# A change to a kernel

A Trainium2 kernel in Tile. Each change is traced through the code before it is run; then its result is given, and at the end why.

## The kernel

This version passes the check below. Lines that stand in the diff are not repeated here, as marked.

~~~python
import math
from contextlib import ExitStack
import concourse.bass as bass
import concourse.tile as tile
from concourse import mybir
from concourse.masks import make_identity
from concourse._compat import with_exitstack
FP = mybir.dt.float32
AF = mybir.ActivationFunctionType
ALU = mybir.AluOpType
AX = mybir.AxisListType
# ... lines 12 to 17 stand in the diff
    tc: tile.TileContext,
    x: bass.AP,
    enc: bass.AP,
    mask: bass.AP,
    wq_w: bass.AP,
    wq_b: bass.AP,
    wk_w: bass.AP,
    wk_b: bass.AP,
    wv_w: bass.AP,
    wv_b: bass.AP,
    wo_w: bass.AP,
    wo_b: bass.AP,
    wf_re: bass.AP,
    wf_im: bass.AP,
    ffn_b: bass.AP,
    dft_cos: bass.AP,
    dft_sin: bass.AP,
    out: bass.AP,
):
    nc = tc.nc
    B, S, D = x.shape
    K = enc.shape[1]
    DH = 32
    H = D // DH
    NC = D // P
    NR = P // DH
    HH = H // 2
    TG = 4
    GQ = TG * P
    assert K == P and S % GQ == 0 and NC == 4 and NR == 4
# ... lines 48 to 54 stand in the diff
        tc.tile_pool(name="ps_sc", bufs=2, space=bass.MemoryType.PSUM)
    )
    ps_tp = ctx.enter_context(
        tc.tile_pool(name="ps_tp", bufs=2, space=bass.MemoryType.PSUM)
    )
# ... lines 60 to 131 stand in the diff
            nc.tensor.transpose(ps[:, c, :], src[:, c * P : (c + 1) * P], ident)
        if eng is nc.scalar:
# ... lines 134 to 265 stand in the diff
        ]
        for g in range(NC):
            for r in range(NR):
# ... lines 269 to 318 stand in the diff
                h = g * NR + r
# ... lines 320 to 408 stand in the diff
    "mask_Bx1xSxS2_fk0",
    "L0_xattn_wq_w",
    "L0_xattn_wq_b",
    "L0_xattn_wk_w",
    "L0_xattn_wk_b",
    "L0_xattn_wv_w",
    "L0_xattn_wv_b",
    "L0_xattn_wo_w",
    "L0_xattn_wo_b",
    "L0_ffn_w_freq_real",
    "L0_ffn_w_freq_imag",
    "L0_ffn_bias",
]
def kernel(**inputs):
    import numpy as np
    import concourse.bacc as bacc
    from concourse.bass_utils import run_bass_kernel_spmd
    arrays = {f"in_{n}_dram": np.ascontiguousarray(inputs[n]) for n in _INS}
    d = arrays["in_x_dram"].shape[-1]
    turn = np.arange(d)
    angle = 2.0 * np.pi * (np.outer(turn, turn) % d) / d
    arrays["dft_cos_dram"] = np.cos(angle).astype(np.float32)
    arrays["dft_sin_dram"] = np.sin(angle).astype(np.float32)
    nc = bacc.Bacc("TRN2", target_bir_lowering=False, num_devices=1)
    args = [
        nc.dram_tensor(n, a.shape, mybir.dt.from_np(a.dtype), kind="ExternalInput").ap()
        for n, a in arrays.items()
    ]
    shape = arrays["in_x_dram"].shape
    args.append(nc.dram_tensor("out_0_dram", shape, FP, kind="ExternalOutput").ap())
    with tile.TileContext(nc) as tc:
        kernel_body(tc, *args)
    r = run_bass_kernel_spmd(nc, [arrays], core_ids=[0])
    return r.results[0]["out_0_dram"]
~~~

## The check

Each version is built for the chip and then run in the instruction-level simulator with its race detector on. The run must end, and the outputs must be finite and agree with the reference within bounds. A version can fail by a data race, a semaphore race, a deadlock, NaN or inf, wrong values, a read of memory that it has not written, or a refusal by the build. The simulator fills memory that was never written with NaN and refuses most reads of bytes that still belong to an earlier tile. Tile gives a tile its slot at its first write; tiles of one tag take their slots in the order in which the code first writes them, while other ready work may be reordered; a deadlock over slots is found when the kernel is built.

## Change 1, to the kernel above

~~~diff
--- before.py
+++ after.py
@@ -12,6 +12,7 @@
 P = 128
 LN_EPS = 1e-5
 MASKED = -1e9
+UNIT = -MASKED
 @with_exitstack
 def kernel_body(
     ctx: ExitStack,
@@ -48,7 +49,6 @@
     SCALE = 1.0 / math.sqrt(DH)
     const = ctx.enter_context(tc.tile_pool(name="const", bufs=1))
     big = ctx.enter_context(tc.tile_pool(name="big", bufs=1))
-    xp = ctx.enter_context(tc.tile_pool(name="xp", bufs=13))
     work = ctx.enter_context(tc.tile_pool(name="work", bufs=2))
     small = ctx.enter_context(tc.tile_pool(name="small", bufs=4))
     ps_sc = ctx.enter_context(
@@ -60,72 +60,74 @@
     ps_mm = ctx.enter_context(
         tc.tile_pool(name="ps_mm", bufs=2, space=bass.MemoryType.PSUM)
     )
+    HD = D // 2
+    HC = NC // 2
     def big_tile(tag, bufs, name):
         return big.tile([P, NC, D], FP, tag=tag, bufs=bufs, name=name)
-    def load_matrix(t, src, eng):
-        eng.dma_start(t, src.rearrange("(c p) n -> p c n", p=P))
-        return t
-    def load_const(src, name, eng):
-        t = const.tile([P, NC, D], FP, tag=name, name=name)
-        return load_matrix(t, src, eng)
-    def load_columns(src, name):
-        t = const.tile([P, NC], FP, tag=name, name=name)
-        nc.scalar.dma_start(t, src.rearrange("(c p) -> p c", p=P))
-        return t
-    def load_rows(src, name):
-        t = const.tile([P, D], FP, tag=name, name=name)
-        nc.scalar.dma_start(t, src.partition_broadcast(P))
-        return t
-    ident = const.tile([P, P], FP, tag="ident", name="ident")
+    def chunks(rows):
+        return rows.rearrange("(c p) n -> p c n", p=P)
+    def const_tile(shape, name):
+        return const.tile(shape, FP, tag=name, name=name)
+    ident = const_tile([P, P], "ident")
     make_identity(nc, ident)
-    flip = const.tile([P, P], FP, tag="flip", name="flip")
+    ctx.enter_context(tc.manual_schedule())
+    flip = const_tile([P, P], "flip")
     nc.vector.tensor_copy(flip, ident[:, P - 1 :: -1])
-    power = const.tile([P, 2 * TG], FP, tag="power", name="power")
+    power = const_tile([P, TG], "power")
     nc.vector.memset(power, -0.5)
-    enc_sb = []
-    for b in range(B):
-        e = work.tile([P, D], FP, tag="norm", name=f"enc_{b}")
-        nc.sync.dma_start(e, enc[b])
-        enc_sb.append(e)
-    wk = load_matrix(big_tile("qT", 2, "wk"), wk_w, nc.scalar)
-    wv = load_matrix(big_tile("qT", 2, "wv"), wv_w, nc.scalar)
-    bk = load_columns(wk_b, "bk")
-    bq = load_columns(wq_b, "bq")
-    bv = load_rows(wv_b, "bv")
+    wr = big_tile("x", 4, "wr")
+    wi = big_tile("x", 4, "wi")
+    row0 = work.tile([1, 2, D], FP, tag="w", bufs=5, name="row0")
     def load_group(i):
         b, q0 = divmod(i * GQ, S)
-        xs, ms = [], []
+        xs = big_tile("x", 4, f"x_{i}")
         for t in range(TG):
-            xt = xp.tile([P, D], FP, tag="x", name=f"x_{i}_{t}")
-            nc.sync.dma_start(xt, x[b, q0 + t * P : q0 + (t + 1) * P, :])
-            xs.append(xt)
+            nc.sync.dma_start(xs[:, t, :], x[b, q0 + t * P : q0 + (t + 1) * P, :])
+        return b, q0, xs
+    def load_mask(i):
+        b, q0 = divmod(i * GQ, S)
         mt = work.tile([P, TG, K], FP, tag="mask", name=f"mask_{i}")
         nc.sync.dma_start(
             mt, mask[b, 0, q0 : q0 + GQ, :].rearrange("(t p) k -> p t k", p=P)
         )
-        return b, q0, xs, mt
-    loaded = load_group(0)
-    wq = load_const(wq_w, "wq", nc.sync)
-    HD = D // 2
-    HC = NC // 2
-    def chunks(rows):
-        return rows.rearrange("(c p) n -> p c n", p=P)
-    def load_halves(name, src, eng):
-        t = big_tile("pt", 6, name)
-        eng.dma_start(t[:, :HC, :], chunks(src[1 : HD + 1, :]))
-        eng.dma_start(t[:, HC:, :], chunks(src[HD:, :]))
-        return t
-    wr = load_halves("wr", wf_re, nc.scalar)
-    dft = big_tile("pt", 6, "dft")
-    nc.sync.dma_start(dft[:, :HC, :], chunks(dft_cos[HD:, :]))
-    wi = load_halves("wi", wf_im, nc.sync)
-    nc.sync.dma_start(dft[:, HC:, :], chunks(dft_sin[HD:, :]))
-    row0 = const.tile([1, 2, D], FP, tag="row0", name="row0")
+        return mt
+    groups = {}
+    masks = {}
+    enc_sb = []
+    for b in range(B):
+        e = work.tile([P, D], FP, tag="norm", bufs=3, name=f"enc_{b}")
+        nc.sync.dma_start(e, enc[b])
+        enc_sb.append(e)
+    wk = big_tile("qT", 2, "wk")
+    nc.scalar.dma_start(wk, chunks(wk_w))
+    bk = const_tile([P, NC], "bk")
+    nc.scalar.dma_start(bk, wk_b.rearrange("(c p) -> p c", p=P))
+    bq = const_tile([P, NC], "bq")
+    nc.scalar.dma_start(bq, wq_b.rearrange("(c p) -> p c", p=P))
+    groups[0] = load_group(0)
+    wq = const_tile([P, NC, D], "wq")
+    nc.scalar.dma_start(wq, chunks(wq_w))
+    masks[0] = load_mask(0)
+    wv = big_tile("qT", 2, "wv")
+    nc.scalar.dma_start(wv, chunks(wv_w))
+    bv = const_tile([P, D], "bv")
+    nc.scalar.dma_start(bv, wv_b.partition_broadcast(P))
+    groups[1] = load_group(1)
+    nc.scalar.dma_start(wr[:, :HC, :], chunks(wf_re[1 : HD + 1, :]))
+    nc.sync.dma_start(wi[:, :HC, :], chunks(wf_im[1 : HD + 1, :]))
+    nc.scalar.dma_start(wr[:, HC:, :], chunks(wf_re[HD:, :]))
+    nc.sync.dma_start(wi[:, HC:, :], chunks(wf_im[HD:, :]))
     nc.scalar.dma_start(row0[:, 0, :], wf_re[0:1, :])
     nc.scalar.dma_start(row0[:, 1, :], wf_im[0:1, :])
-    wo = load_const(wo_w, "wo", nc.scalar)
-    bo = load_rows(wo_b, "bo")
-    bf = load_rows(ffn_b, "bf")
+    dft = big_tile("pt", 5, "dft")
+    nc.sync.dma_start(dft[:, :HC, :], chunks(dft_cos[HD:, :]))
+    nc.scalar.dma_start(dft[:, HC:, :], chunks(dft_sin[HD:, :]))
+    wo = const_tile([P, NC, D], "wo")
+    nc.sync.dma_start(wo, chunks(wo_w))
+    bo = const_tile([P, D], "bo")
+    nc.scalar.dma_start(bo, wo_b.partition_broadcast(P))
+    bf = const_tile([P, D], "bf")
+    nc.scalar.dma_start(bf, ffn_b.partition_broadcast(P))
     def transpose_rows(dst, src, name, eng):
         ps = ps_tp.tile([P, NC, P], FP, tag="tp", name=f"tp_{name}")
         for c in range(NC):
@@ -134,132 +136,71 @@
             nc.scalar.copy(dst, ps)
         else:
             eng.tensor_copy(dst, ps)
-    def statistics(xs, mv, at, name):
-        for t in range(TG):
-            st = small.tile([P, 6], FP, tag="st", name=f"st_{name}_{t}")
-            nc.vector.bn_stats(st, xs[t])
-            nc.vector.bn_aggr(mv[:, at + t, :], st)
-    def inverse_deviations(rstd, mv, first, end):
-        r = rstd[:, first:end]
-        nc.gpsimd.tensor_scalar(r, mv[:, first:end, 1], LN_EPS, None, ALU.add)
-        nc.gpsimd.tensor_tensor(r, r, power[:, first:end], ALU.pow)
-    def normalized(xt, mv, rstd, at, name):
-        n = work.tile([P, D], FP, tag="norm", name=f"norm_{name}")
-        nc.vector.tensor_scalar(
-            n, xt, mv[:, at, 0:1], rstd[:, at : at + 1], ALU.subtract, ALU.mult
-        )
-        return n
-    encT = const.tile([P, NC, B * K], FP, tag="encT", name="encT")
-    for b in range(B):
-        transpose_rows(
-            encT[:, :, b * K : (b + 1) * K], enc_sb[b], f"enc_{b}", nc.vector
-        )
-    kT = const.tile([P, NC, B * K], FP, tag="kT", name="kT")
-    for g in range(NC):
-        ps = ps_mm.tile([P, D], FP, tag="mm", name=f"k_{g}")
+    def chain(name, lhs, rhs, width=D):
+        ps = ps_mm.tile([P, D], FP, tag="mm", name=name)
         for c in range(NC):
             nc.tensor.matmul(
-                ps[:, : B * K],
-                wk[:, c, g * P : (g + 1) * P],
-                encT[:, c, :],
-                start=(c == 0),
-                stop=(c == NC - 1),
-            )
+                ps[:, :width], lhs(c), rhs(c), start=(c == 0), stop=(c == NC - 1)
+            )
+        return ps[:, :width]
+    def statistics(xt, mv, name):
+        st = small.tile([P, 6], FP, tag="st", name=f"st_{name}")
+        nc.vector.bn_stats(st, xt)
+        nc.vector.bn_aggr(mv, st)
+    def inverse_deviations(rstd, var):
+        nc.gpsimd.tensor_scalar(rstd, var, LN_EPS, None, ALU.add)
+        nc.gpsimd.tensor_tensor(rstd, rstd, power[:, : rstd.shape[1]], ALU.pow)
+    def normalize(dst, src, mv, rstd):
         nc.vector.tensor_scalar(
-            kT[:, g, :], ps[:, : B * K], bk[:, g : g + 1], SCALE, ALU.add, ALU.mult
+            dst, src, mv[:, 0:1], rstd, ALU.subtract, ALU.mult
         )
-    v = const.tile([P, B, D], FP, tag="v", name="v")
-    for b in range(B):
-        ps = ps_mm.tile([P, D], FP, tag="mm", name=f"v_{b}")
-        for c in range(NC):
-            nc.tensor.matmul(
-                ps,
-                encT[:, c, b * K : (b + 1) * K],
-                wv[:, c, :],
-                start=(c == 0),
-                stop=(c == NC - 1),
-            )
-        nc.vector.tensor_tensor(v[:, b, :], ps, bv, ALU.add)
-    m_ffn = const.tile([P, NC, D], FP, tag="m_ffn", name="m_ffn")
-    def ffn_matrix():
-        nc.vector.memset(dft[0:1, HC, :], 1.0)
-        folded = []
-        for name, t, other, sign in (("wr", wr, 1, -1.0), ("wi", wi, 0, 1.0)):
-            f = big_tile("pt", 6, f"rows_{name}")
-            for c in range(HC):
-                low = ps_mm.tile([P, D], FP, tag="mm", name=f"low_{name}_{c}")
-                nc.tensor.matmul(low, flip, t[:, HC - 1 - c, :], start=True, stop=True)
-                high = t[:, HC + c, :]
-                nc.vector.tensor_tensor(f[:, c, :], low, high, ALU.add)
-                nc.vector.tensor_tensor(f[:, HC + c, :], high, low, ALU.subtract)
-            nc.scalar.copy(f[0:1, 0, :], t[0:1, HC, :])
-            nc.scalar.mul(f[0:1, HC, :], row0[:, other, :], sign)
-            folded.append(f)
-        fr, fi = folded
-        cols = big.tile([P, 4, HC, HD], FP, tag="pt", bufs=6, name="cols")
-        up, down = slice(HD + 1, D), slice(HD - 1, 0, -1)
-        rp, rm, ip, im = fr[:, :HC, :], fr[:, HC:, :], fi[:, :HC, :], fi[:, HC:, :]
-        for k, (x1, x2, op, first) in enumerate(
-            (
-                (rp[:, :, up], rp[:, :, down], ALU.add, rp[:, :, HD : HD + 1]),
-                (im[:, :, up], im[:, :, down], ALU.add, im[:, :, HD : HD + 1]),
-                (ip[:, :, down], ip[:, :, up], ALU.subtract, rp[:, :, 0:1]),
-                (rm[:, :, up], rm[:, :, down], ALU.subtract, im[:, :, 0:1]),
-            )
-        ):
-            nc.vector.tensor_tensor(cols[:, k, :, 1:], x1, x2, op)
-            nc.scalar.copy(cols[:, k, :, 0:1], first)
-        half = big.tile([P, 2, HC, D], FP, tag="pt", bufs=6, name="half")
-        for what in range(2):
-            for g in range(HC):
-                ps = ps_mm.tile([P, D], FP, tag="mm", name=f"half_{what}_{g}")
-                for i in range(NC):
-                    nc.tensor.matmul(
-                        ps,
-                        cols[:, 2 * what + i // HC, i % HC, g * P : (g + 1) * P],
-                        dft[:, i, :],
-                        start=(i == 0),
-                        stop=(i == NC - 1),
-                    )
-                nc.scalar.copy(half[:, what, g, :], ps)
-        for g in range(NC):
-            ps = ps_mm.tile([P, D], FP, tag="mm", name=f"m_{g}")
-            for i in range(NC):
-                nc.tensor.matmul(
-                    ps,
-                    half[:, i // HC, i % HC, g * P : (g + 1) * P],
-                    dft[:, i, :],
-                    start=(i == 0),
-                    stop=(i == NC - 1),
-                )
-            nc.scalar.mul(m_ffn[:, g, :], ps, 1.0 / D)
-    def relative(i, xs):
-        rel = []
+    rels, stats, xnTs, qTs = {}, {}, {}, {}
+    def relative(i):
+        xs = groups[i][2]
+        rels[i] = []
         for t in range(TG):
-            d = work.tile([P, D], FP, tag="rel", bufs=5, name=f"rel_{i}_{t}")
-            nc.vector.tensor_scalar(d, xs[t], xs[t][:, 0:1], None, ALU.subtract)
-            nc.gpsimd.tensor_tensor(xs[t], xs[t], bo, ALU.add)
-            rel.append(d)
-        return rel
-    def queries(i, rel, mv, rstd, at):
-        xnT = big_tile("xnT", 1, f"xnT_{i}")
+            d = work.tile([P, D], FP, tag="rel", bufs=4, name=f"rel_{i}_{t}")
+            nc.gpsimd.tensor_scalar(d, xs[:, t, :], xs[:, t, 0:1], None, ALU.subtract)
+            rels[i].append(d)
+    def query_statistics(i):
+        mv = small.tile([P, TG, 2], FP, tag="mv", name=f"mv_{i}")
+        rstd = small.tile([P, TG], FP, tag="rstd", name=f"rstd_{i}")
+        stats[i] = mv, rstd
         for t in range(TG):
-            n = normalized(rel[t], mv, rstd, at + t, f"a{i}_{t}")
-            transpose_rows(xnT[:, :, t * P : (t + 1) * P], n, f"a{i}_{t}", nc.vector)
-        qT = big_tile("qT", 2, f"qT_{i}")
-        for g in range(NC):
-            ps = ps_mm.tile([P, GQ], FP, tag="mm", name=f"q_{i}_{g}")
-            for c in range(NC):
-                nc.tensor.matmul(
-                    ps,
-                    wq[:, c, g * P : (g + 1) * P],
-                    xnT[:, c, :],
-                    start=(c == 0),
-                    stop=(c == NC - 1),
-                )
-            nc.vector.tensor_scalar(qT[:, g, :], ps, bq[:, g : g + 1], None, ALU.add)
-        return qT
-    def probabilities(i, t, b, qT, mt):
+            statistics(rels[i][t], mv[:, t, :], f"a{i}_{t}")
+        inverse_deviations(rstd, mv[:, :, 1])
+    def query_norm(i, t):
+        mv, rstd = stats[i]
+        normalize(rels[i][t], rels[i][t], mv[:, t, :], rstd[:, t : t + 1])
+    def query_transposes(i):
+        xnTs[i] = big_tile("xnT", 1, f"xnT_{i}")
+        for t in range(TG):
+            transpose_rows(
+                xnTs[i][:, :, t * P : (t + 1) * P], rels[i][t], f"a{i}_{t}", nc.scalar
+            )
+    class Queries:
+        def __init__(self, i, g):
+            self.i, self.g = i, g
+        def pe(self):
+            i, g = self.i, self.g
+            if g == 0:
+                qTs[i] = big_tile("qT", 2, f"qT_{i}")
+            self.ps = chain(
+                f"q_{i}_{g}",
+                lambda c: wq[:, c, g * P : (g + 1) * P],
+                lambda c: xnTs[i][:, c, :],
+            )
+        def evict(self):
+            nc.scalar.activation(
+                qTs[self.i][:, self.g, :],
+                self.ps,
+                AF.Identity,
+                bias=bq[:, self.g : self.g + 1],
+            )
+        on_vector = False
+    weights = {}
+    def scores(i, t):
+        b = groups[i][0]
         sc = [
             ps_sc.tile([P, 2, NC, K], FP, tag="sc", name=f"sc_{i}_{t}_{hf}")
             for hf in range(2)
@@ -269,50 +210,63 @@
                 rows = slice(r * DH, (r + 1) * DH)
                 nc.tensor.matmul(
                     sc[r // 2][:, r % 2, g, :],
-                    qT[rows, g, t * P : (t + 1) * P],
+                    qTs[i][rows, g, t * P : (t + 1) * P],
                     kT[rows, g, b * K : (b + 1) * K],
                     start=True,
                     stop=True,
                 )
-        mrow = mt[:, t, :].unsqueeze(1).to_broadcast([P, HH, K])
-        ws = []
-        for hf in range(2):
-            n = f"{i}_{t}_{hf}"
-            w = work.tile([P, HH, K], FP, tag="w", bufs=5, name=f"w_{n}")
+        return sc
+    class Softmax:
+        def __init__(self, i, t, hf, sc):
+            self.n = f"{i}_{t}_{hf}"
+            self.sc = sc
+            self.mrow = masks[i][:, t, :].unsqueeze(1).to_broadcast([P, HH, K])
+        def masked(self):
+            self.w = work.tile([P, HH, K], FP, tag="w", bufs=5, name=f"w_{self.n}")
             nc.vector.tensor_tensor(
-                w, sc[hf].rearrange("p r g k -> p (r g) k"), mrow, ALU.mult
-            )
-            low = work.tile([P, HH, K], FP, tag="low", name=f"low_{n}")
-            nc.vector.tensor_scalar(low, w, 0.0, MASKED, ALU.is_equal, ALU.mult)
-            nc.vector.tensor_tensor(w, w, low, ALU.add)
-            nmax = small.tile([P, HH], FP, tag="nmax", name=f"nmax_{n}")
-            nc.vector.tensor_reduce(nmax, w, AX.X, ALU.max, negate=True)
-            den = small.tile([P, HH], FP, tag="den", name=f"den_{n}")
+                self.w, self.sc.rearrange("p r g k -> p (r g) k"), self.mrow, ALU.mult
+            )
+        def maxima(self):
+            w = self.w
+            nc.vector.scalar_tensor_tensor(w, w, 0.0, w, ALU.is_equal, ALU.subtract)
+            self.nmax = small.tile([P, HH], FP, tag="nmax", name=f"nmax_{self.n}")
+            nc.vector.tensor_reduce(self.nmax, w, AX.X, ALU.min)
+            nc.vector.tensor_scalar(self.nmax, self.nmax, UNIT, None, ALU.mult)
+        def exponentials(self):
+            w = self.w
+            self.den = small.tile([P, HH], FP, tag="den", name=f"den_{self.n}")
             for h in range(HH):
                 nc.scalar.activation(
                     w[:, h, :],
                     w[:, h, :],
                     AF.Exp,
-                    bias=nmax[:, h : h + 1],
-                    accum_out=den[:, h : h + 1],
+                    bias=self.nmax[:, h : h + 1],
+                    scale=-UNIT,
+                    accum_out=self.den[:, h : h + 1],
                 )
-            rden = small.tile([P, HH], FP, tag="rden", name=f"rden_{n}")
-            nc.vector.reciprocal(rden, den)
+        def divided(self):
+            w = self.w
+            rden = small.tile([P, HH], FP, tag="rden", name=f"rden_{self.n}")
+            nc.vector.reciprocal(rden, self.den)
             nc.gpsimd.tensor_tensor(
                 w, w, rden.unsqueeze(2).to_broadcast([P, HH, K]), ALU.mult
             )
-            ws.append(w)
-        return ws
-    def transposed_weights(i, t, ws, pts):
+    pts = {}
+    def transposed_weights(i, t):
+        if t == 0:
+            pts[i] = [big_tile("pt", 5, f"pt_{i}_{g}") for g in range(NC)]
+        ws = weights.pop((i, t))
         for g in range(NC):
             ps = ps_tp.tile([P, NR, P], FP, tag="tp", name=f"tpw_{i}_{t}_{g}")
             for r in range(NR):
                 nc.tensor.transpose(
-                    ps[:, r, :], ws[r // 2][:, (r % 2) * NC + g, :], ident
+                    ps[:, r, :], ws[r // 2].w[:, (r % 2) * NC + g, :], ident
                 )
-            nc.scalar.copy(pts[g][:, :, t * P : (t + 1) * P], ps)
-    def context(i, b, pts):
-        cT = big_tile("cT", 1, f"cT_{i}")
+            nc.scalar.copy(pts[i][g][:, :, t * P : (t + 1) * P], ps)
+    cTs = {}
+    def context(i):
+        b = groups[i][0]
+        cT = cTs[i] = big_tile("cT", 1, f"cT_{i}")
         for g in range(NC):
             ps = ps_mm.tile([P, GQ], FP, tag="mm", name=f"c_{i}_{g}")
             for r in range(NR):
@@ -320,89 +274,339 @@
                 nc.tensor.matmul(
                     ps[r * DH : (r + 1) * DH, :],
                     v[:, b, h * DH : (h + 1) * DH],
-                    pts[g][:, r, :],
+                    pts[i][g][:, r, :],
                     start=True,
                     stop=True,
                 )
             nc.scalar.copy(cT[:, g, :], ps)
-        return cT
-    def project(i, xs, cT):
+    def output_bias(i):
+        xs = groups[i][2]
         for t in range(TG):
-            ps = ps_mm.tile([P, D], FP, tag="mm", name=f"o_{i}_{t}")
-            for g in range(NC):
+            nc.gpsimd.tensor_tensor(xs[:, t, :], xs[:, t, :], bo, ALU.add)
+    fstats = {}
+    class Project:
+        def __init__(self, i, t):
+            self.i, self.t = i, t
+        def pe(self):
+            i, t = self.i, self.t
+            self.ps = chain(
+                f"o_{i}_{t}",
+                lambda c: cTs[i][:, c, t * P : (t + 1) * P],
+                lambda c: wo[:, c, :],
+            )
+        def evict(self):
+            xt = groups[self.i][2][:, self.t, :]
+            nc.vector.tensor_tensor(xt, self.ps, xt, ALU.add)
+            n = f"f{self.i}_{self.t}"
+            mv = small.tile([P, 2], FP, tag="mvf", name=f"mv_{n}")
+            rstd = small.tile([P, 1], FP, tag="rstdf", name=f"rstd_{n}")
+            statistics(xt, mv, n)
+            inverse_deviations(rstd, mv[:, 1:2])
+            fstats[self.i, self.t] = mv, rstd
+        on_vector = True
+    norms, nTs = {}, {}
+    def ffn_norm(i, t):
+        xt = groups[i][2][:, t, :]
+        mv, rstd = fstats.pop((i, t))
+        n = work.tile([P, D], FP, tag="norm", bufs=3, name=f"norm_f{i}_{t}")
+        normalize(n, xt, mv, rstd)
+        nc.gpsimd.tensor_tensor(xt, xt, bf, ALU.add)
+        norms[i, t] = n
+    def ffn_transposes(i, t):
+        nTs[i, t] = work.tile([P, NC, P], FP, tag="nT", name=f"nT_{i}_{t}")
+        transpose_rows(nTs[i, t], norms.pop((i, t)), f"f{i}_{t}", nc.scalar)
+    class Ffn:
+        def __init__(self, i, t):
+            self.i, self.t = i, t
+        def pe(self):
+            nT = nTs.pop((self.i, self.t))
+            self.ps = chain(
+                f"y_{self.i}_{self.t}",
+                lambda c: nT[:, c, :],
+                lambda c: m_ffn[:, c, :],
+            )
+        def evict(self):
+            b, q0, xs = groups[self.i]
+            xt = xs[:, self.t, :]
+            nc.vector.tensor_tensor(xt, self.ps, xt, ALU.add)
+            nc.sync.dma_start(
+                out[b, q0 + self.t * P : q0 + (self.t + 1) * P, :], xt
+            )
+        on_vector = True
+    encT = work.tile([P, NC, B * K], FP, tag="w", bufs=5, name="encT")
+    kT = const_tile([P, NC, B * K], "kT")
+    v = const_tile([P, B, D], "v")
+    def keys():
+        for b in range(B):
+            transpose_rows(
+                encT[:, :, b * K : (b + 1) * K], enc_sb[b], f"enc_{b}", nc.scalar
+            )
+        for g in range(NC):
+            ps = chain(
+                f"k_{g}",
+                lambda c: wk[:, c, g * P : (g + 1) * P],
+                lambda c: encT[:, c, :],
+                B * K,
+            )
+            nc.vector.tensor_scalar(
+                kT[:, g, :], ps, bk[:, g : g + 1], SCALE / UNIT, ALU.add, ALU.mult
+            )
+    class Values:
+        def __init__(self, b):
+            self.b = b
+        def pe(self):
+            self.ps = chain(
+                f"v_{self.b}",
+                lambda c: encT[:, c, self.b * K : (self.b + 1) * K],
+                lambda c: wv[:, c, :],
+            )
+        def evict(self):
+            nc.vector.tensor_tensor(v[:, self.b, :], self.ps, bv, ALU.add)
+        on_vector = True
+    m_ffn = const_tile([P, NC, D], "m_ffn")
+    half = big_tile("pt", 5, "half")
+    cols = big.tile([P, 4, HC, HD], FP, tag="cT", bufs=1, name="cols")
+    class FoldRows:
+        def __init__(self, name, t, other, sign):
+            self.name, self.t, self.other, self.sign = name, t, other, sign
+        def pe(self):
+            self.low = []
+            for c in range(HC):
+                low = ps_mm.tile([P, D], FP, tag="mm", name=f"low_{self.name}_{c}")
                 nc.tensor.matmul(
-                    ps,
-                    cT[:, g, t * P : (t + 1) * P],
-                    wo[:, g, :],
-                    start=(g == 0),
-                    stop=(g == NC - 1),
+                    low, flip, self.t[:, HC - 1 - c, :], start=True, stop=True
                 )
-            nc.vector.tensor_tensor(xs[t], ps, xs[t], ALU.add)
-    def ffn(i, t, b, q0, xt, mv, rstd):
-        n = normalized(xt, mv, rstd, t, f"f{i}_{t}")
-        nc.gpsimd.tensor_tensor(xt, xt, bf, ALU.add)
-        nT = work.tile([P, NC, P], FP, tag="nT", name=f"nT_{i}_{t}")
-        transpose_rows(nT, n, f"f{i}_{t}", nc.scalar)
-        ps = ps_mm.tile([P, D], FP, tag="mm", name=f"y_{i}_{t}")
-        for c in range(NC):
-            nc.tensor.matmul(
-                ps, nT[:, c, :], m_ffn[:, c, :], start=(c == 0), stop=(c == NC - 1)
-            )
-        nc.vector.tensor_tensor(xt, ps, xt, ALU.add)
-        nc.sync.dma_start(out[b, q0 + t * P : q0 + (t + 1) * P, :], xt)
-    def norm_tiles(i):
-        mv = small.tile([P, 2 * TG, 2], FP, tag="mv", name=f"mv_{i}")
-        rstd = small.tile([P, 2 * TG], FP, tag="rstd", name=f"rstd_{i}")
-        return mv, rstd
+                self.low.append(low)
+        def evict(self):
+            t = self.t
+            for c in range(HC):
+                nc.vector.tensor_tensor(t[:, c, :], self.low[c], t[:, HC + c, :], ALU.add)
+            nc.vector.tensor_copy(t[0:1, 0, :], t[0:1, HC, :])
+            for c in range(HC):
+                high = t[:, HC + c, :]
+                nc.vector.tensor_tensor(high, high, self.low[c], ALU.subtract)
+            nc.vector.tensor_scalar(
+                t[0:1, HC, :], row0[:, self.other, :], self.sign, None, ALU.mult
+            )
+        on_vector = True
+    def fold_columns():
+        nc.vector.memset(dft[0:1, HC, :], 1.0)
+        up, down = slice(HD + 1, D), slice(HD - 1, 0, -1)
+        rp, rm, ip, im = wr[:, :HC, :], wr[:, HC:, :], wi[:, :HC, :], wi[:, HC:, :]
+        for k, (x1, x2, op, first) in enumerate(
+            (
+                (rp[:, :, up], rp[:, :, down], ALU.add, rp[:, :, HD : HD + 1]),
+                (im[:, :, up], im[:, :, down], ALU.add, im[:, :, HD : HD + 1]),
+                (ip[:, :, down], ip[:, :, up], ALU.subtract, rp[:, :, 0:1]),
+                (rm[:, :, up], rm[:, :, down], ALU.subtract, im[:, :, 0:1]),
+            )
+        ):
+            nc.vector.tensor_tensor(cols[:, k, :, 1:], x1, x2, op)
+            nc.vector.tensor_copy(cols[:, k, :, 0:1], first)
+    class Half:
+        def __init__(self, what, g):
+            self.what, self.g = what, g
+        def pe(self):
+            what, g = self.what, self.g
+            self.ps = chain(
+                f"half_{what}_{g}",
+                lambda i: cols[:, 2 * what + i // HC, i % HC, g * P : (g + 1) * P],
+                lambda i: dft[:, i, :],
+            )
+        def evict(self):
+            nc.scalar.copy(half[:, self.what * HC + self.g, :], self.ps)
+        on_vector = False
+    class FfnMatrix:
+        def __init__(self, g):
+            self.g = g
+        def pe(self):
+            g = self.g
+            self.ps = chain(
+                f"m_{g}",
+                lambda i: half[:, i, g * P : (g + 1) * P],
+                lambda i: dft[:, i, :],
+            )
+        def evict(self):
+            nc.scalar.mul(m_ffn[:, self.g, :], self.ps, 1.0 / D)
+        on_vector = False
+    class Do:
+        def __init__(self, f, *args):
+            self.f, self.args = f, args
+        def pe(self):
+            self.f(*self.args)
+        def evict(self):
+            pass
+        on_vector = False
+    carried = []
+    def run(job, carry=False):
+        job.pe()
+        if carry:
+            carried.append(job)
+        else:
+            job.evict()
+    def slot(tile_of, first, turned, then, gpsimd=(), after_first=(), after_second=()):
+        halves = None
+        if tile_of is not None:
+            i, t = tile_of
+            sc = scores(i, t)
+            halves = [Softmax(i, t, hf, sc[hf]) for hf in range(2)]
+            weights[i, t] = halves
+            halves[0].masked()
+        while carried:
+            carried.pop(0).evict()
+        for f, *args in gpsimd:
+            f(*args)
+        if halves:
+            halves[0].maxima()
+        late = []
+        for job in first:
+            job.pe()
+            if job.on_vector:
+                late.append(job)
+            else:
+                job.evict()
+        if turned is not None:
+            transposed_weights(*turned)
+        if halves:
+            halves[0].exponentials()
+            halves[1].masked()
+        for job in late:
+            job.evict()
+        for f, *args in after_first:
+            f(*args)
+        if halves:
+            halves[1].maxima()
+        chains = [k for k, job in enumerate(then) if not isinstance(job, Do)]
+        split = chains[0] + 1 if chains else 0
+        for job in then[:split]:
+            run(job)
+        for f, *args in after_second:
+            f(*args)
+        if halves:
+            halves[1].exponentials()
+            halves[0].divided()
+        for k, job in enumerate(then[split:], split):
+            run(job, carry=bool(halves) and k == len(then) - 1)
+        if halves:
+            halves[1].divided()
+    relative(0)
+    query_statistics(0)
+    keys()
+    for t in range(TG):
+        query_norm(0, t)
+    query_transposes(0)
+    for g in range(NC):
+        run(Queries(0, g))
+    relative(1)
+    query_statistics(1)
+    for t in range(TG):
+        query_norm(1, t)
     ngroups = B * S // GQ
-    mv, rstd = norm_tiles("first")
-    rel = relative(0, loaded[2])
-    statistics(rel, mv, TG, "a0")
-    inverse_deviations(rstd, mv, TG, 2 * TG)
-    qT = queries(0, rel, mv, rstd, TG)
-    ffn_matrix()
-    prev = None
-    for i in range(ngroups + 1):
-        here = i < ngroups
-        ahead = i + 1 < ngroups
-        if here:
-            b, q0, xs, mt = loaded
-            pts = [big_tile("pt", 6, f"pt_{i}_{g}") for g in range(NC)]
-        if ahead:
-            loaded = load_group(i + 1)
-        mv, rstd = norm_tiles(i)
-        next_qT = None
-        waiting = None
-        for t in range(TG):
-            if here:
-                ws = probabilities(i, t, b, qT, mt)
-            if waiting is not None:
-                transposed_weights(i, t - 1, waiting, pts)
-            waiting = ws if here else None
-            if t == 0:
-                if prev is not None:
-                    pi, pb, pq0, pxs, cT = prev
-                    project(pi, pxs, cT)
-                    statistics(pxs, mv, 0, f"f{pi}")
-                if ahead:
-                    rel = relative(i + 1, loaded[2])
-                    statistics(rel, mv, TG, f"a{i + 1}")
-                if prev is not None or ahead:
-                    inverse_deviations(
-                        rstd,
-                        mv,
-                        0 if prev is not None else TG,
-                        2 * TG if ahead else TG,
-                    )
-            if t == 1 and ahead:
-                next_qT = queries(i + 1, rel, mv, rstd, TG)
-            if t >= 2 and prev is not None:
-                for u in (2 * t - 4, 2 * t - 3):
-                    ffn(pi, u, pb, pq0, pxs[u], mv, rstd)
-        if here:
-            transposed_weights(i, TG - 1, waiting, pts)
-            prev = (i, b, q0, xs, context(i, b, pts))
-        qT = next_qT
+    last = ngroups - 1
+    for i in range(ngroups):
+        p, pp, n, nn = i - 1, i - 2, i + 1, i + 2
+        if nn <= last:
+            groups[nn] = load_group(nn)
+        if n <= last:
+            masks[n] = load_mask(n)
+        q = [Queries(n, g) for g in range(NC)] if n <= last else []
+        o = [Project(p, t) for t in range(TG)] if p >= 0 else []
+        f = [Ffn(p, t) for t in range(TG)] if p >= 0 else []
+        if i == 0:
+            slot(
+                (i, 0),
+                [Values(0)],
+                None,
+                [
+                    Do(query_transposes, 1),
+                    Values(1),
+                    FoldRows("wr", wr, 1, -1.0),
+                    FoldRows("wi", wi, 0, 1.0),
+                    q[0],
+                ],
+            )
+            slot(
+                (i, 1),
+                [q[1]],
+                (i, 0),
+                [q[2], q[3]],
+                gpsimd=[(relative, nn)],
+                after_first=[(fold_columns,)],
+                after_second=[(query_statistics, nn)],
+            )
+            slot(
+                (i, 2),
+                [Half(0, 0)],
+                (i, 1),
+                [Half(0, 1), Half(1, 0), Half(1, 1)],
+                after_second=[(query_norm, nn, 0), (query_norm, nn, 1)],
+            )
+            slot(
+                (i, 3),
+                [FfnMatrix(0)],
+                (i, 2),
+                [
+                    FfnMatrix(1),
+                    FfnMatrix(2),
+                    Do(query_transposes, nn),
+                    FfnMatrix(3),
+                ],
+                after_first=[(query_norm, nn, 2), (query_norm, nn, 3)],
+            )
+            continue
+        slot(
+            (i, 0),
+            [Ffn(pp, 3)] if pp >= 0 else q[:1],
+            (p, 3),
+            (q[:2] if pp >= 0 else q[1:2]) + [Do(context, p)],
+            gpsimd=[(output_bias, p)],
+        )
+        slot(
+            (i, 1),
+            q[2:3],
+            (i, 0),
+            o[:1] + q[3:],
+            gpsimd=[(relative, nn)] if nn <= last else [],
+            after_second=[(query_statistics, nn)] if nn <= last else [],
+        )
+        slot(
+            (i, 2),
+            o[1:2],
+            (i, 1),
+            [o[2], Do(ffn_transposes, p, 0), o[3]],
+            after_first=[(ffn_norm, p, 0)],
+            after_second=[(ffn_norm, p, 1)]
+            + ([(query_norm, nn, 0), (query_norm, nn, 1)] if nn <= last else []),
+        )
+        slot(
+            (i, 3),
+            [f[0], Do(ffn_transposes, p, 1)],
+            (i, 2),
+            [Do(ffn_transposes, p, 2), f[1], Do(ffn_transposes, p, 3)]
+            + ([Do(query_transposes, nn)] if nn <= last else [])
+            + [f[2]],
+            after_first=[(ffn_norm, p, 2)]
+            + ([(query_norm, nn, 2), (query_norm, nn, 3)] if nn <= last else []),
+            after_second=[(ffn_norm, p, 3)],
+        )
+    while carried:
+        carried.pop(0).evict()
+    output_bias(last)
+    run(Ffn(last - 1, 3))
+    transposed_weights(last, 3)
+    context(last)
+    o = [Project(last, t) for t in range(TG)]
+    f = [Ffn(last, t) for t in range(TG)]
+    run(o[0])
+    run(o[1])
+    ffn_norm(last, 0)
+    for t in range(TG):
+        ffn_transposes(last, t)
+        if t + 2 < TG:
+            run(o[t + 2])
+        run(f[t])
+        if t + 1 < TG:
+            ffn_norm(last, t + 1)
 _INS = [
     "x",
     "ctx_1024",
~~~

### Trace

1. The diff in order.
   - Hunk 1 adds `UNIT = -MASKED` = 1e9.
   - Hunk 2 drops pool `xp` (13 bufs).
   - Hunk 3 adds `manual_schedule()` and shrinks `power`. It puts `wr`, `wi` and all groups in `big` tag "x" (4), `row0` in "w" (5), and `dft` in "pt", now 5 slots instead of 6. It reorders the loads.
   - Hunk 4 adds `chain`, folds the mask differently, and splits queries into norm, transposes and `Queries`. "rel" goes to 4 bufs.
   - Hunk 5 adds `Softmax` and creates `pts[i]` inside `transposed_weights`.
   - Hunk 6 adds `Project`, `Ffn`, `encT` in "w", `half` in "pt", `cols` in "cT", in-place `FoldRows`, `carried`, `slot` and the hand-written order.

2. Softmax arithmetic. `kT` is scaled by `SCALE / UNIT`, so w holds score/1e9. `scalar_tensor_tensor(w, w, 0.0, w, ALU.is_equal, ALU.subtract)` gives -w for a live element and 1 for a masked zero. The minimum times 1e9 is minus the largest score. The activation computes exp(-1e9*w + nmax), that is exp(score - max). A masked element gets about exp(-1e9) = 0. The values hold.

3. PSUM. An `sc` tile is 2*4*128*4 = 4 KiB, 2 banks, with 2 bufs: 4 banks. "tp" takes 2 and "mm" takes 2, for a total of 8. Can "mm" block? In slot (0,0) `Values(0)` holds one tile until `late`, and the transposes use "tp". `Values(1)` then runs and evicts. Each `FoldRows` takes two tiles and evicts both before the next job. `q[0]` is carried, and the next slot evicts it before its first job. Two slots are enough.

4. `FoldRows` in place. For c = 0,1, `t[:, c, :] = low[c] + t[:, HC + c, :]`. Both flips, reading `t[:, 1]` and `t[:, 0]`, are issued before these writes, and Tile orders the overwrites after those reads. Row 0 is copied from `t[0:1, HC, :]` before `high` is overwritten. `low[c]` stays allocated until the subtraction. The order is sound.

5. Tag "w", 5 slots. `row0`, `encT`, `w_0_0_0` and `w_0_0_1` take four and `w_0_1_0` takes the fifth. `w_0_1_1` comes after `encT` was last read by `Values(1)` and `row0` by `FoldRows("wi")`, both in slot (0,0). At B = 2, `encT` is 4 KiB like the others. This tag does not block there.

6. Tag "x", 4 slots. `x_0`, `x_1`, `wr` and `wi` fill it. `x_2` is requested at the start of i=0. Its DMA waits on sync for `wr` or `wi`, both last read in `fold_columns`. Does anything before `fold_columns` need `x_2`? `relative(2)` on GpSimd precedes it in the code, but VectorE reaches `fold_columns` with only masked/maxima work before it. The `divided()` work that the turned weights need precedes `relative(2)` on GpSimd. VectorE first uses `rels[2]` in `query_statistics`, after `fold_columns`. That wait is satisfied.

7. Same tag, i=2, if there are at least five groups. `load_group(4)` on `nc.sync` needs a fifth live group's slot. `x_0` is released only by the output DMA of `Ffn(0, 3)` in slot (2,0), also on `nc.sync` and later in manual order. That would be a cycle on one queue. With four groups, `nn <= last` stops it. S and B are not printed, so this remains conditional.

8. Tag "pt", 5 slots, by first write:
   - `dft`: DMAs in the prologue, slot 1.
   - `pt_0_0` to `pt_0_3`: slot (0,1) runs `transposed_weights(0, 0)`. Its `nc.scalar.copy(pts[i][g][:, :, t * P : (t + 1) * P], ps)` first writes each of the four. Slots 2 to 5.
   - `half`: slot (0,2) has `first` = `[Half(0, 0)]`. This job is not `on_vector`, so `nc.scalar.copy(half[:, self.what * HC + self.g, :], self.ps)` is issued at once. It is the sixth tile.

   Is any of the five released by then?

9. Releases. `dft` is the rhs of every `Half` and of every `FfnMatrix` up to g=3 in slot (0,3). `FfnMatrix` also reads `half`, so `dft` cannot end before `half` has been written. Each `pt_0_g` still gets t=1 in slot (0,2), t=2 in slot (0,3), and t=3 in slot (1,0), then is read by `context(0)` in slot (1,0). On ScalarE the copies for t=1..3 are queued behind the blocked `half` copy. All five stay live.

10. Could the order have been different? `half = big_tile("pt", 5, "half")` is called early, but the slot is given at the first write, and `half` is written only in `Half.evict`. `ctx.enter_context(tc.manual_schedule())` leaves the copies as written. Even with reordering, six tiles must coexist: `half` overlaps `dft`, and the pt tiles, written first in code order, are last read in `context(0)`, whose "mm" tiles come after those of the `FfnMatrix` jobs that read `half`. The old code ran `ffn_matrix()` before any pt tile and had 6 slots.

11. Space, with B = 2. const is about 39 KiB, big is 32+16+8+8+40 = 104, and work is about 6+20+4+8+4 = 42. Some 185 KiB against about 208 usable leaves no overflow. Tag "cT": `cols` is last read by `Half(1, 1)` in slot (0,2), and `cT_0` comes in slot (1,0). That would be fine if reached.

12. Weighing. Softmax, PSUM and folding close. The five-group cycle depends on unprinted shapes. The "pt" cycle depends on none beyond the asserted NC == 4: `half` waits for a slot held by `dft`, which ends only after `half` is read, or by pt tiles whose remaining writers stand behind `half` on ScalarE. The forecast is a deadlock over slots found at build.

Verdict before the run: it deadlocks (chance of passing: 6 in 100).

### Result

The version deadlocked.

~~~text
DeadlockException: Deadlock detected!
Tile mask_2_776 (needed by I-777, InstDMACopy from kernel.py::90) is waiting for a slot of tag 'mask' of pool 'work' (bufs=2); all of that tag's slots are held by mask_0_107, mask_1_286.
Tile half_137 (needed by I-568, InstTensorCopy from kernel.py::417) is waiting for a slot of tag 'pt' of pool 'big' (bufs=5); all of that tag's slots are held by dft_124, pt_0_0_444, pt_0_1_445, pt_0_2_446, pt_0_3_447.
Tile tpw_0_1_2_581 (needed by I-582, InstMatmult from kernel.py::262) is waiting for a slot of tag 'tp' of pool 'ps_tp' (bufs=2); all of that tag's slots are held by tpw_0_1_0_569, tpw_0_1_1_575.
If the tiles on a line above must be live at the same time, raise bufs= for their tag or give some of them another tag.
  line 643, in kernel: with tile.TileContext(nc) as tc:
~~~

## Trying a fix

Steps 8 and 9 found this: `half_137` waits at I-568 for "pt" with bufs=5, held by `dft_124` and `pt_0_0_444` to `pt_0_3_447`; `mask_2_776` and `tpw_0_1_2_581` wait downstream. `half` needs a slot elsewhere: "x" has one after `fold_columns`, without extra memory.

~~~diff
--- before.py
+++ after.py
@@ -365,5 +365,5 @@
         on_vector = True
     m_ffn = const_tile([P, NC, D], "m_ffn")
-    half = big_tile("pt", 5, "half")
+    half = big_tile("x", 4, "half")
     cols = big.tile([P, 4, HC, HD], FP, tag="cT", bufs=1, name="cols")
     class FoldRows:
~~~

`fold_columns` frees `wr` and `wi`; `x_2` takes one slot and `half` the other, while "pt" keeps `dft` and four pt tiles. `x_3`, if present, waits for `half` until `FfnMatrix(3)`, which needs nothing queued behind that load on sync. Memory does not grow. The main remaining risk is the five-group cycle over "x", since the shapes are unprinted; four groups pass that point. Success looks likely. Chance of passing: 84 in 100.

The patched version deadlocked.

~~~text
DeadlockException: Deadlock detected!
Tile x_4_1313 (needed by I-1314, InstDMACopy from kernel.py::85) is waiting for a slot of tag 'x' of pool 'big' (bufs=4); all of that tag's slots are held by x_0_100, x_1_113, x_2_281, x_3_771.
If the tiles on a line above must be live at the same time, raise bufs= for their tag or give some of them another tag.
  line 643, in kernel: with tile.TileContext(nc) as tc:
~~~

### A second try, on top of the first

The first fault is gone: `half` no longer appears, and another fault that it hid now shows. Step 7 foresaw it for five groups, and the run proves at least five. `x_4_1313` waits at I-1314 for tag "x" with bufs=4, held by `x_0_100`, `x_1_113`, `x_2_281` and `x_3_771`. At i=2 the changed loop issues `load_group(4)` on sync before slot (2, 0), where `Ffn(0, 3)` issues the last output DMA of `x_0` on that same queue. The load therefore blocks the store that would free its slot, and every later i repeats this with `pp` and `nn`. A repair can queue the load behind that store and before `relative(nn)` in slot (i, 1). Moving it there needs no memory, unlike a fifth buffer.

~~~diff
--- before.py
+++ after.py
@@ -506,5 +506,5 @@
     for i in range(ngroups):
         p, pp, n, nn = i - 1, i - 2, i + 1, i + 2
-        if nn <= last:
+        if i == 0 and nn <= last:
             groups[nn] = load_group(nn)
         if n <= last:
@@ -562,4 +562,6 @@
             gpsimd=[(output_bias, p)],
         )
+        if nn <= last:
+            groups[nn] = load_group(nn)
         slot(
             (i, 1),
~~~

In slot (i, 0), `Ffn(pp, 3)` is evicted in `late`, so its store now precedes the load that takes that group's slot. `relative(nn)` still follows the load, and i=0 keeps its order. The mask load stays in front and needs `masks[n - 2]`, last used in slot (i - 1, 3). At i=1 the load only waits for `half`. No tag grows. The remaining risk is a fault in later iterations or the tail that no run has reached. Chance of passing: 88 in 100.

The patched version passed the check.

The patch cures the fault: both cycles are gone in the run, which timed nothing and was not made on a chip. "every later i repeats this" is too wide: the loop stops loading once `nn` exceeds `last`. The loop still loads two groups ahead. From i=2 the moved load needs the slot that the store of `Ffn(pp, 3)` frees, so with four slots it could not have gone out before that store. At i=1 slot (1, 0) issues nothing on sync, and `x_3` waits for the reads of `half` in either place. A fifth "x" buffer was the other place to mend, untried and costing 8 KiB.

## Why change 1 failed

Two cycles decided the case. The rule for both comes from the statement of the check and the messages: a tile takes its slot at its first write and keeps it until its last use, so a first write may not wait for a use that must come after it.

For `half`, the old code was protected because `ffn_matrix()` ran before any pt tile was written, in a tag of 6 slots. Placing `half` in "x" uses room that `wr` and `wi` leave after the folding.

The second cycle runs through one queue. Under `manual_schedule()`, a load that needs a slot must stand behind the store that frees it when both are issued on sync. The old loop loaded only one group ahead. In code order at most three groups, or twelve tiles, were then live in the 13 buffers of `xp`. The change loads two groups ahead while an older group still has its last store to come, which makes four live groups and a fifth requested.

On a chip. The build stops while the instructions are being ordered, so no program exists and nothing reaches a chip.

The trace in hindsight. The forecast before the first run was right, and steps 8 and 9 decided it. Step 7 was conditional on an unprinted group count. The second run settles it: `load_group(4)` was reached, so there are at least five groups and that cycle was real. The first try named this risk, yet gave 84 in 100 and left it open, although step 7 had already traced it. Step 1 is false in placing the new mask folding in hunk 4: it stands in hunk 5, in `Softmax.maxima`, and no later step rests on the hunk number. Step 6 is false in "VectorE reaches `fold_columns` with only masked/maxima work before it": slot (0,0) also issues the `Values` and `FoldRows` evictions and the `divided()` reciprocals there. Its conclusion survives, since none of them needs `x_2`. Step 10 leans on a guess about what `manual_schedule()` does, but its slot count does not need it.

To carry over. When one-time setup is interleaved with a main loop that shares its tag, list the tiles of that tag by first write and count those still awaiting a write or read at each new first write. When loads run further ahead, do the same for each load, and check that the store that frees its slot is not queued behind it.
